# A change to a kernel

A Trainium2 kernel in raw Bass. Each change is traced through the code before it is run; then its result is given, and at the end why.

## The inputs

From the reference program:

~~~python
kernel_name = 'mk_conv_attn_hybrid_d2_conv_nchw256_r2_6672eb'
~~~

The reference program's inputs, by name, type and shape:

~~~text
x: float32 [8, 128, 32, 32]
L0_conv_Wq: float32 [64, 128]
L0_conv_bq: float32 [64]
L0_conv_Wk: float32 [64, 128]
L0_conv_bk: float32 [64]
L0_conv_Wv: float32 [64, 128]
L0_conv_bv: float32 [64]
L0_conv_Wo: float32 [128, 64]
L0_conv_bo: float32 [128]
L1_attn_W_in: float32 [584, 128]
L1_attn_conv_w: float32 [320, 4]
L1_attn_conv_b: float32 [320]
L1_attn_dt_bias: float32 [8]
L1_attn_A_log: float32 [8]
L1_attn_Dp: float32 [8]
L1_attn_gnorm_w: float32 [256]
L1_attn_norm_w: float32 [128]
L1_attn_W_out: float32 [128, 256]
L1_ffn_router_w: float32 [8, 128]
L1_ffn_w1: float32 [8, 128, 128]
L1_ffn_b1: float32 [8, 128]
L1_ffn_w2: float32 [8, 128, 128]
L1_ffn_b2: float32 [8, 128]
~~~

## The kernel

This version passes the check below. Parts that the changes do not touch are left out, as marked.

~~~python
from contextlib import ExitStack
import concourse.bass as bass
from concourse import mybir
ALU = mybir.AluOpType
ACT = mybir.ActivationFunctionType
F32 = mybir.dt.float32
F32R = mybir.dt.float32r
AX_X = mybir.AxisListType.X
# ... lines 9 to 15 stand in the diff
    B, C, N = x.shape
    DK = bqk.shape[0] // 2
    DV = wv.shape[1]
    NT = N // P
    GN_EPS = 1e-5
    R = N // DV
# ... lines 22 to 24 left out
    HD = DI // NH
# ... lines 26 to 32 stand in the diff
    EXPERT_STEPS = 18
    with ExitStack() as ctx:
        def sb(name, shape, dt=F32):
            return ctx.enter_context(nc.sbuf_tensor(name, shape, dt))
        def sem(name):
# ... lines 38 to 48 stand in the diff
        gm = sb("gm", [P, B, 2])
        gvar = sb("gvar", [P, B])
# ... lines 51 to 67 left out
        ones_f = sb("ones_f", [P, P])
# ... lines 69 to 72 left out
        def asb(name, shape, dt=F32):
            return A.enter_context(nc.sbuf_tensor(name, shape, dt))
        def msb(name, shape, dt=F32):
            return M.enter_context(nc.sbuf_tensor(name, shape, dt))
# ... lines 77 to 89 stand in the diff
        o_t = asb("o_t", [P, N])
        o_n = asb("o_n", [P, NT, DV])
# ... lines 92 to 95 left out
        gmean = asb("gmean", [P, P])
        w_qk = asb("w_qk", [P, 2 * DK])
# ... lines 98 to 116 stand in the diff
        dta = msb("dta", [P, NT * NH])
# ... lines 118 to 127 left out
        for u in range(2):
            xs.append(msb(f"xs{u}", [P, NT, DI]))
            zs.append(msb(f"zs{u}", [P, 2, N]))
# ... lines 131 to 137 stand in the diff
        eo = [msb(f"eo{u}", [P, NT * NH]) for u in range(2)]
# ... lines 139 to 147 left out
        srs = msb("srs", [P, NT])
# ... lines 149 to 195 left out
        picture_loaded = sem("picture_loaded")
# ... lines 197 to 217 left out
        pv_product = sem("pv_product")
        o_parts_copied = sem("o_parts_copied")
        o_folded = sem("o_folded")
# ... lines 221 to 226 stand in the diff
        e_weights_split = sem("e_weights_split")
# ... lines 228 to 247 left out
        e_sum_turned = sem("e_sum_turned")
# ... lines 249 to 257 stand in the diff
        m_residual_ready = sem("m_residual_ready")
        m_normed_turned = sem("m_normed_turned")
        m_xh_ready = sem("m_xh_ready")
        m_xl_ready = sem("m_xl_ready")
# ... lines 262 to 274 left out
        m_inner_ready = sem("m_inner_ready")
# ... lines 276 to 294 left out
        m_x_updated = sem("m_x_updated")
        m_dve_step = sem("m_dve_step")
        m_rstd_ready = sem("m_rstd_ready")
        m_gated_ready = sem("m_gated_ready")
        m_squares_summed = sem("m_squares_summed")
# ... lines 300 to 307 left out
        T = ps[:, 4:6, :]
        O = ps[:, 6:8, :]
        lo_banks, hi_banks = ps[:, 0:2, :], ps[:, 2:4, :]
# ... lines 311 to 324 left out
        def by_picture(b, banks):
            return O if isinstance(b, int) and b == 0 else banks
        def attended(engine, body):
            body(0, 0, True, False)
            with engine.Fori(0, B // 2 - 1) as i:
                for odd in range(2):
                    body(2 * i + (1 + odd), 1 - odd, False, False)
            body(B - 1, 1, False, True)
        @block.sync
# ... lines 334 to 340 stand in the diff
                    sp.wait_ge(picture_loaded, 16 * (b + 1))
# ... lines 342 to 397 left out
            with sp.Fori(0, B // 2) as i:
                for u in range(2):
# ... lines 400 to 403 left out
                    sp.sem_inc(out_free, 1)
        @block.gpsimd
        def _(pool):
            nc.gpsimd.memset(decf[:], 0.0)
            nc.gpsimd.memset(neg_one[:], -1.0)
            nc.gpsimd.memset(neg_half[:], -0.5).then_inc(consts_set, 1)
            pool.wait_ge(consts_set, 1)
            for n, (b0, b1) in enumerate(stat_groups):
# ... lines 412 to 428 stand in the diff
                    pool.wait_ge(m_x_gathered, 3 * b + 2)
                if c >= 2 or not isinstance(b, int) or b > 0:
                    pool.wait_ge(m_y_product, NT * b + c - 1)
                nc.gpsimd.tensor_tensor(heads(xdt[c % 2][:]), heads(xs[u][:, c, :]), per_head(dts[u][:, c, :]),
                                        ALU.mult).then_inc(m_xdt_ready, 1)
            def decayed(b, u):
                pool.wait_ge(m_row_factors_spread, 64 * (b + 1))
                pool.sem_inc(wait_carrier, 1)
# ... lines 437 to 449 left out
            def weighted(b, u):
# ... lines 451 to 454 left out
                for c0, c1 in ((0, 4), (4, NT - 1)):
                    nc.gpsimd.tensor_tensor(
                        xw[:, c0:c1, :].rearrange("p c (h d) -> p (c h) d", h=NH),
                        xs[u][:, c0:c1, :].rearrange("p c (h d) -> p (c h) d", h=NH),
                        wend[u][:, c0:c1, :].rearrange("p c (h o) -> p (c h) o", o=1).to_broadcast([P, (c1 - c0) * NH, HD]),
                        ALU.mult).then_inc(m_xw_ready, 1)
# ... lines 461 to 472 stand in the diff
                    if c + 1 < NT:
# ... lines 474 to 490 left out
            def start_sum(b, u):
# ... lines 492 to 494 left out
                nc.gpsimd.tensor_tensor(acc[u][:].rearrange("p t c -> p (t c)"), X[:, b, :],
                                        un[:].rearrange("p t c -> p (t c)"), ALU.add).then_inc(e_sum_started, 1)
            def experts(b, u, first, last):
# ... lines 498 to 505 stand in the diff
            scanned(pool, scan)
# ... lines 507 to 509 left out
        def _(pe):
# ... lines 511 to 515 left out
            def scores(b, u, j, start=False):
# ... lines 517 to 525 left out
                for h in range(2):
                    last = nc.tensor.matmul(S[j % 2][:, h, :], q_b[u][:, j * P:(j + 1) * P],
                                            k_a[u][:, h * BANK:(h + 1) * BANK], start=False, stop=True)
                last.then_inc(scores_ready, 1)
# ... lines 530 to 536 stand in the diff
            def values(b):
# ... lines 538 to 551 left out
            def pv(b, u, h, quarter):
                if quarter == 0:
                    pe.wait_ge(pt_left_ready, NT * b + 4 * (h + 1))
                    pe.wait_ge(pt_right_ready, NT * b + 4 * (h + 1))
                    if h == 0 and not (isinstance(b, int) and b == B - 1):
                        pe.wait_ge(v_ready, b + 2)
# ... lines 558 to 564 stand in the diff
            def fold_parts(b):
# ... lines 566 to 569 left out
# ... lines 570 to 584 stand in the diff
                        if late_pv[quarter] == slot:
# ... lines 586 to 598 left out
            def attend(b, u, first, last):
                for j in range(NT):
                    if j + 2 < NT:
                        scores(b, u, j + 2)
                    elif not last:
                        scores(b + 1, 1 - u, j + 2 - NT)
                    beside(b, u, first, last, j)
                    turn(b, j, start=first)
# ... lines 607 to 616 stand in the diff
                        pe.wait_ge(var_ready, 3)
            def cols(banks, t, w):
                q = BANK // w
                return banks[:, t // q, (t % q) * w:(t % q + 1) * w]
# ... lines 621 to 624 left out
            def group(b, u, g, h):
# ... lines 626 to 631 stand in the diff
                        pe.wait_ge(m_conv_ready, 3 * b + 1)
                r = slice(h * BANK, (h + 1) * BANK)
                last = split((hi_banks, lo_banks, hi_banks)[g][:, h, :], (w_xh[:, g, :], w_xl[:, g, :]),
# ... lines 635 to 660 stand in the diff
                    nc.tensor.matmul(o, xh[:, r], w_dt[:].rearrange("p k h -> p (k h)"), start=True, stop=False)
                    last = nc.tensor.matmul(o, xl[:, r], w_dt[:].rearrange("p k h -> p (k h)"), start=False, stop=True)
                last.then_inc(m_z_product, 1)
            def gates(b, u, g, h):
# ... lines 665 to 676 left out
            def turn_x(b, u, g):
# ... lines 678 to 766 left out
            def scan(b, u, first, last):
                for c in range(NT):
                    if c == 0:
                        decay(b, u, 0, first)
                        if not first:
                            pe.wait_ge(m_gated_ready, NT * b)
# ... lines 773 to 780 stand in the diff
# ... lines 781 to 785 left out
                    if c >= 2 or not first:
                        pe.wait_ge(m_gated_ready, NT * b + c - 1)
# ... lines 788 to 797 left out
                    elif c == 4:
                        pe.wait_ge(e_weights_split, 1)
                        pe.wait_ge(m_x_updated, B - 1)
                        logits(0, 0)
                    elif c == 6:
# ... lines 803 to 812 stand in the diff
                    if at == slot:
                        part(b, u, *of)
# ... lines 815 to 899 left out
            pe.wait_ge(m_xl_ready, 1)
# ... lines 901 to 912 stand in the diff
            pe.wait_ge(m_gated_ready, NT * B)
# ... lines 914 to 922 left out
        def _(act):
# ... lines 924 to 927 left out
            def k_high(b, u):
                nc.scalar.activation(k_a[u][0:DK].rearrange("p (a n) -> p a n", a=2), O[DK:2 * DK],
                                     ACT.Identity, bias=b_qk[DK:2 * DK, 0:1]).then_inc(qk_high_ready, 1)
            def exponentials(b, u, j, start=False):
# ... lines 932 to 934 left out
                nc.scalar.activation(probs[:, j % 2, :].rearrange("p (a n) -> p a n", a=2), S[j % 2], ACT.Exp,
# ... lines 936 to 942 stand in the diff
                act.wait_ge(pv_product, 2 * b + 2)
                nc.scalar.activation(o_t[:].rearrange("p (a n) -> p a n", a=2), O, ACT.Copy).then_inc(o_parts_copied, 1)
# ... lines 945 to 951 left out
            def attend(b, u, first, last):
                for j in range(NT):
                    if j + 1 < NT:
                        exponentials(b, u, j + 1, start=first)
# ... lines 956 to 970 stand in the diff
                    if j == NT - 1 and last:
# ... lines 972 to 999 stand in the diff
                nc.scalar.activation(two(cacc[u][:, g, :]), banks, ACT.Identity, bias=cb[:, g:g + 1],
                                     scale=cw[:, g, DCONV - 1:DCONV]).then_inc(m_tap_ready, 1)
            def steps(b, u):
                act.wait_ge(m_z_product, 3 * b + 1)
                nc.scalar.activation(dtp[:].rearrange("p t k h -> p (t k h)"), lo_banks[:, 0, 0:2 * NT * NH],
                                     ACT.Copy).then_inc(m_dt_copied, 1)
            def silus(b, u):
# ... lines 1007 to 1015 left out
            def softplus(b, u):
# ... lines 1017 to 1032 left out
            def gather_b(b, u):
# ... lines 1034 to 1045 left out
                                     ACT.Exp).then_inc(m_decay_ready, 1)
# ... lines 1047 to 1054 stand in the diff
                    if not last:
# ... lines 1056 to 1064 stand in the diff
                    if not last:
# ... lines 1066 to 1068 left out
                    elif c == 3:
# ... lines 1070 to 1079 stand in the diff
                        part(b, u, *of)
            def token_norm(b):
# ... lines 1082 to 1085 left out
                for t in range(NT):
                    last = nc.scalar.activation(un[:, t, :], X[:, b, t * P:(t + 1) * P], ACT.Identity,
                                                bias=enb[:, t:t + 1], scale=ers[:, t:t + 1])
# ... lines 1089 to 1124 left out
            k_high(0, 0)
# ... lines 1126 to 1132 stand in the diff
            square(B - 1, NT - 1)
            act.wait_ge(m_x_updated, B)
# ... lines 1135 to 1139 left out
        def _(dve):
# ... lines 1141 to 1147 stand in the diff
            own = [0]
            def link(ins):
                own[0] += 1
                ins.then_inc(dve_linked, 1)
# ... lines 1152 to 1165 left out
            def prepare_mamba():
# ... lines 1167 to 1183 left out
                link(nc.vector.tensor_scalar(a_neg[:], a_neg[:], -1.0, None, ALU.mult))
# ... lines 1185 to 1191 stand in the diff
                nc.vector.scalar_tensor_tensor(q_a[u][DK:2 * DK].rearrange("p (a n) -> p a n", a=2), O[0:DK],
                                               b_qk[0:DK, 0:1],
                                               q_a[u][0:DK].bitcast(F32).rearrange("p (a n) -> p a n", a=2),
                                               ALU.add, ALU.subtract).then_inc(qk_low_ready, 1)
# ... lines 1196 to 1201 left out
            def v_parts(b, u):
                dve.wait_ge(v_product, b + 1)
                v_bias = b_v[:].rearrange("p (o v) -> p o v", o=1).to_broadcast([P, NT, DV])
                nc.vector.tensor_tensor(v_f[u][:], O[:, 0, :].rearrange("p (k v) -> p k v", v=DV), v_bias,
                                        ALU.add).then_inc(v_ready, 1)
            def maximum(b, j):
                dve.wait_ge(scores_ready, NT * b + j + 1)
# ... lines 1209 to 1215 stand in the diff
                nc.vector.reciprocal(rinv[:], rsum[u][:]).then_inc(sum_inverse_ready, 1)
                dve.wait_ge(sum_inverse_ready, b + 1)
                dve.wait_ge(o_folded, b + 1)
                nc.vector.tensor_tensor(o_n[:], O[:, 0, :].rearrange("p (k v) -> p k v", v=DV),
                                        rinv[:].rearrange("p (k o) -> p k o", o=1).to_broadcast([P, NT, DV]),
# ... lines 1221 to 1238 stand in the diff
                    if slot == q_low_at:
# ... lines 1240 to 1244 left out
            def attend(b, u, first, last):
                for j in range(NT):
                    if j + 2 < NT:
                        maximum(b, j + 2)
# ... lines 1249 to 1256 stand in the diff
                        own[0] += 1
                        dve.wait_ge(dve_linked, own[0])
                        moments(1)
                    if j == 1 and first:
                        variances(1)
                    if first and 1 <= j < B - 1:
                        aggregated = statistics(j + 1)
                    if first and j == NT - 1:
                        link(aggregated)
                        moments(2)
                        variances(2)
                    if j < NT - 1:
# ... lines 1269 to 1278 stand in the diff
                return t.rearrange("p (h d) -> p h d", h=NH)
            def per_head(t, d=HD):
                return t.rearrange("p (h o) -> p h o", o=1).to_broadcast([t.shape[0], NH, d])
            def tile(t, banks=lo_banks):
                return banks[:, t // 4, (t % 4) * P:(t % 4 + 1) * P]
            def front(b, u):
# ... lines 1285 to 1287 left out
                def step(ins):
# ... lines 1289 to 1310 stand in the diff
                    banks = (hi_banks, lo_banks, hi_banks)[g][0:rows].rearrange("p a n -> p (a n)")
                    if k == 1:
                        dve.wait_ge(m_tap_ready, 3 * b + g + 1)
                    ins = nc.vector.scalar_tensor_tensor(cacc[u][0:rows, g, k:N], banks[:, 0:N - k],
# ... lines 1315 to 1320 left out
                def steps():
                    dve.wait_ge(m_dt_copied, b + 1)
                    step(nc.vector.tensor_tensor(dtr[:], dtp[:, :, 0, :], dtp[:, :, 1, :], ALU.add))
                    step(nc.vector.tensor_tensor(dtr[:], dtr[:],
                                                 dtb[:].rearrange("p (o h) -> p o h", o=1).to_broadcast([P, NT, NH]),
                                                 ALU.add))
                    nc.vector.scalar_tensor_tensor(dta[:], xf, -1.0, xf, ALU.mult,
                                                   ALU.max).then_inc(m_exponent_ready, 1)
                def softplus(half):
# ... lines 1330 to 1342 left out
                def exponents():
# ... lines 1344 to 1352 left out
                def ends():
                    dve.wait_ge(m_factors_ready, b + 1)
                    nc.vector.tensor_tensor(wend[u][:].rearrange("p c h -> p (c h)"), eo[u][:], df,
                                            ALU.mult).then_inc(m_wend_ready, 1)
                def inner():
                    assert n[0] == DVE_FRONT_STEPS, n
                    dve.wait_ge(m_inner_product, b + 1)
                    nc.vector.tensor_tensor(g_sb[u][:], hi_banks.rearrange("p a (t s) -> p (a t) s", s=P),
# ... lines 1361 to 1371 stand in the diff
                                               g_sb[u][:, c:c + 1, :].to_broadcast([P, NH, P]),
                                               ALU.min, ALU.mult).then_inc(m_mix_ready, 1)
            def states(b):
                dve.wait_ge(m_increments_product, b + 1)
                dve.wait_ge(m_decf_ready, 2 * b + 2)
                nc.vector.tensor_tensor_scan(state[:].rearrange("p g d c -> p (g d c)"),
                                             decf[:].rearrange("p g d c -> p (g d c)"),
                                             ps[:, 7, 0:2 * DS * (NT - 1)], 0.0, ALU.mult,
                                             ALU.add).then_inc(m_state_ready, 1)
            def mean_square(b):
                dve.wait_ge(m_squares_summed, b + 1)
                nc.vector.tensor_scalar(sve[:].rearrange("p (k a) -> p a k", a=2), ps[:, 6:8, DI:DI + NT // 2], 1.0 / DI, GN2_EPS, ALU.mult,
                                        ALU.add).then_inc(m_square_mean_ready, 1)
# ... lines 1385 to 1393 stand in the diff
                    if at == slot:
                        part(*of)
            def scan(b, u, first, last):
                if not last:
                    parts = front(b + 1, 1 - u)
                else:
                    statistics, low, largest, places, softmax, weights, turned, biases = scores(0, 0)
# ... lines 1401 to 1441 left out
                def step(ins):
                    n[0] += 1
                    ins.then_inc(e_dve_step, 1)
                    dve.wait_ge(e_dve_step, EXPERT_STEPS * b + n[0])
                def statistics():
                    for t in range(NT):
                        last = nc.vector.bn_stats(est[:, t, :], X[:, b, t * P:(t + 1) * P])
                    step(last)
                    dve.sem_inc(wait_carrier, 1)
                    for t in range(NT):
                        last = nc.vector.bn_aggr(emv[:, t, :], est[:, t, :])
                    step(last)
                    nc.vector.tensor_scalar(eve[:], emv[:, :, 1], LN_EPS, None, ALU.add).then_inc(e_var_ready, 1)
# ... lines 1455 to 1520 left out
            first_parts = front(0, 0)
# ... lines 1522 to 1533 left out
            attended(dve, attend)
# ... lines 1535 to 1547 stand in the diff
def kernel(**inputs):
    import numpy as np
    import concourse.bacc as bacc
    from concourse.bass_utils import run_bass_kernel_spmd as run
# ... lines 1552 to 1563 stand in the diff
    }
# ... lines 1565 to 1604 left out
    for name in _INS:
        v = np.ascontiguousarray(a[name])
        arrays[f"in_{name}"] = v
        args.append(nc.dram_tensor(f"in_{name}", v.shape, mybir.dt.from_np(v.dtype), kind="ExternalInput").ap())
# ... lines 1609 to 1612 left out
~~~

## The check

Each version is built for the chip and then run in the instruction-level simulator with its race detector on. The run must end, and the outputs must be finite and agree with the reference within bounds. A version can fail by a data race, a semaphore race, a deadlock, NaN or inf, wrong values, a read of memory that it has not written, or a refusal by the build. The simulator fills memory that was never written with NaN and refuses most reads of bytes that still belong to an earlier tile.

## Change 1, to the kernel above

~~~diff
--- before.py
+++ after.py
@@ -9,7 +9,7 @@
 AX_XY = mybir.AxisListType.XY
 P = 128
 BANK = 512
-def hybrid_kernel(nc, x, wqk, bqk, wv, bv_rows, wo2, bo, ident, fold, group_mean,
+def hybrid_kernel(nc, x, x_tok, wqk, bqk, wv, bv_rows, wo2, bo, ident, fold, group_mean,
                   wz, wx, norm_w, conv_w, conv_b, dt_bias, a_log, d_skip, wout, gnorm_w,
                   tri, ones, sel_rows, head_rows,
                   router, w1, b1, w2, b2_blocks, iota8, out):
@@ -26,7 +26,7 @@
     DS = 32
     DCONV = conv_w.shape[2]
     LN_EPS = 1e-5
-    DVE_FRONT_STEPS = 18
+    DVE_FRONT_STEPS = 15
     F32_EPS = 2.0 ** -23
     GN2_EPS = 1e-5
     NE = w1.shape[1]
@@ -38,11 +38,17 @@
             return ctx.enter_context(nc.semaphore(name))
         ps = ctx.enter_context(nc.psum_tensor("ps", [P, 8, BANK], F32))
         b_qk = sb("b_qk", [P, 1])
-        b_o = sb("b_o", [P, 1])
         id_f = sb("id_f", [P, P])
         neg_half = sb("neg_half", [P, 2 * NT])
         neg_one = sb("neg_one", [P, NT])
         X = sb("X", [P, B, N])
+        bst = sb("bst", [P, NT, 6])
+        bmv = sb("bmv", [P, NT, 2])
+        bve = sb("bve", [P, 2, NT])
+        nmean = sb("nmean", [P, NT])
+        rs = sb("rs", [P, B, 2, NT])
+        rp1 = sb("rp1", [P, B, NT])
+        rnb = sb("rnb", [P, B, 2, NT])
         gst = sb("gst", [P, B, 2, 6])
         gmv = sb("gmv", [P, B, 2])
         gE = sb("gE", [P, B, 2])
@@ -77,13 +83,13 @@
         q_a, q_b, k_a = [asb("q_a0", [P, N], F32R)], [asb("q_b0", [P, N], F32R)], [asb("k_a0", [P, N], F32R)]
         xn = asb("xn", [P, N])
         v_f = [asb("v_f0", [P, NT, DV])]
-        pt = [asb("pt0", [P, NT, N])]
+        pt = asb("pt", [P, NT, N])
         q_a.append(asb("q_a1", [P, N], F32R))
         q_b.append(asb("q_b1", [P, N], F32R))
         k_a.append(asb("k_a1", [P, N], F32R))
         v_f.append(asb("v_f1", [P, NT, DV]))
         probs = asb("probs", [P, 2, N])
-        pt.append(asb("pt1", [P, NT, N]))
+        xc = asb("xc", [P, B, N])
         nmax = asb("nmax", [P, NT])
         rsum = [asb(f"rsum{u}", [P, NT]) for u in range(2)]
         rinv = asb("rinv", [P, NT])
@@ -98,19 +104,11 @@
         w_v = asb("w_v", [P, DV])
         b_v = asb("b_v", [P, DV])
         w_o = asb("w_o", [P, P])
+        b_o = asb("b_o", [P, P])
         A.close()
-        xc = msb("xc", [P, N])
         xt = msb("xt", [P, NT, P])
         xh = msb("xh", [P, N], F32R)
         xl = msb("xl", [P, N], F32R)
-        bst = msb("bst", [P, NT, 6])
-        bmv = msb("bmv", [P, NT, 2])
-        bve = msb("bve", [P, 2, NT])
-        nmean = msb("nmean", [P, NT])
-        rs = msb("rs", [P, 2, NT])
-        rp1 = msb("rp1", [P, NT])
-        rnb = msb("rnb", [P, 2, NT])
-        res = [msb("res0", [P, NT, P])]
         cacc = [msb("cacc0", [P, 3, N])]
         dtp = msb("dtp", [P, NT, 2, NH])
         dtr = msb("dtr", [P, NT, NH])
@@ -131,7 +129,6 @@
             c_dec.append(msb(f"c_dec{u}", [P, NT, 2, P]))
             b_tok.append(msb(f"b_tok{u}", [P, NT, DS]))
             g_sb.append(msb(f"g_sb{u}", [P, NT, P]))
-        res.append(msb("res1", [P, NT, P]))
         cacc.append(msb("cacc1", [P, 3, N]))
         dts = [msb(f"dts{u}", [P, NT, NH]) for u in range(2)]
         wend = [msb(f"wend{u}", [P, NT, NH]) for u in range(2)]
@@ -221,6 +218,9 @@
         o_normed = sem("o_normed")
         wo_product = sem("wo_product")
         x_updated = sem("x_updated")
+        tokens_loaded = [sem("first_tokens_loaded"), sem("other_tokens_loaded")]
+        x_biased = sem("x_biased")
+        m_moments_step = sem("m_moments_step")
         out_stored = sem("out_stored")
         out_free = sem("out_free")
         e_weights_loaded = sem("e_weights_loaded")
@@ -249,9 +249,7 @@
         e_out_ready = sem("e_out_ready")
         e_dve_step = sem("e_dve_step")
         e_weights_high = sem("e_weights_high")
-        m_x_copied = sem("m_x_copied")
         m_rows_written = sem("m_rows_written")
-        m_tokens_turned = sem("m_tokens_turned")
         m_var_ready = sem("m_var_ready")
         m_scales_ready = sem("m_scales_ready")
         m_normed = sem("m_normed")
@@ -334,7 +332,7 @@
         def _(sp):
             def load_pictures(b0, b1):
                 for b in range(b0, b1):
-                    sp.dma_start(X[:, b, :], x[b]).then_inc(picture_loaded, 16)
+                    sp.dma_start(xc[:, b, :], x[b]).then_inc(picture_loaded, 16)
                     if b == 0:
                         for dst, src in loads[:9]:
                             sp.dma_start(dst[:], src).then_inc(attn_weights_loaded, 16)
@@ -412,17 +410,25 @@
                 pool.wait_ge(var_ready, n + 1)
                 nc.gpsimd.tensor_tensor(grs[:, b0:b1], gvar[:, b0:b1], neg_half[:, b0:b1],
                                         ALU.pow).then_inc(rstd_ready, 1)
+            for b in range(B):
+                if b == 0:
+                    pool.wait_ge(tokens_loaded[0], 16 * 2)
+                elif b == 2:
+                    pool.wait_ge(tokens_loaded[1], 16 * (B - 2))
+                xb = X[:, b, :].rearrange("p (t c) -> p t c", c=P)
+                nc.gpsimd.tensor_tensor(xb, xb, b_o[:].rearrange("p (o c) -> p o c", o=1).to_broadcast([P, NT, P]),
+                                        ALU.add).then_inc(x_biased, 1)
             def heads(t):
                 return t.rearrange("p (h d) -> p h d", h=NH)
             def per_head(t):
                 return t.rearrange("p (h o) -> p h o", o=1).to_broadcast([t.shape[0], NH, HD])
-            def norms(b, u):
+            def norms(b):
                 pool.wait_ge(m_var_ready, b + 1)
-                nc.gpsimd.tensor_tensor(rs[:], bve[:], neg_half[:, 0:2 * NT].rearrange("p (n t) -> p n t", n=2),
+                nc.gpsimd.tensor_tensor(rs[:, b], bve[:], neg_half[:, 0:2 * NT].rearrange("p (n t) -> p n t", n=2),
                                         ALU.pow).then_inc(m_rstd_ready, 1)
                 pool.wait_ge(m_rstd_ready, b + 1)
-                nc.gpsimd.tensor_tensor(rp1[:], rs[:, 0, :], ones_f[:, 0:NT], ALU.add)
-                nc.gpsimd.tensor_tensor(rnb[:], rs[:], nmean[:].rearrange("p (o t) -> p o t", o=1).to_broadcast([P, 2, NT]),
+                nc.gpsimd.tensor_tensor(rp1[:, b], rs[:, b, 0, :], ones_f[:, 0:NT], ALU.add)
+                nc.gpsimd.tensor_tensor(rnb[:, b], rs[:, b], nmean[:].rearrange("p (o t) -> p o t", o=1).to_broadcast([P, 2, NT]),
                                         ALU.mult).then_inc(m_scales_ready, 1)
             def operand(b, u, c):
                 if c == 0:
@@ -461,12 +467,13 @@
             def root(b):
                 pool.wait_ge(m_square_mean_ready, b + 1)
                 nc.gpsimd.tensor_tensor(srs[:], sve[:], neg_half[:, 0:NT], ALU.pow).then_inc(m_rms_ready, 1)
-            root_at, norms_at = 0, 0.5
+            root_at = 0
+            def attend(b, u, first, last):
+                if not first:
+                    norms(b - 1)
             def beside(b, u, first, last, slot):
                 if slot == root_at and not first:
                     root(b - 1)
-                if slot == norms_at and not last:
-                    norms(b + 1, 1 - u)
             def scan(b, u, first, last):
                 for c in range(NT):
                     beside(b, u, first, last, c)
@@ -498,8 +505,8 @@
                 if not last:
                     norm(b + 1, 1 - u)
                     start_sum(b + 1, 1 - u)
-            norms(0, 0)
-            pool.wait_ge(x_updated, 2 * B)
+            attended(pool, attend)
+            norms(B - 1)
             decayed(0, 0)
             operand(0, 0, 0)
             weighted(0, 0)
@@ -530,7 +537,7 @@
             def projections(b):
                 pe.wait_ge(xn_ready, b + 1)
                 if not isinstance(b, int) or b > 1:
-                    pe.wait_ge(x_updated, 2 * (b - 1))
+                    pe.wait_ge(x_updated, b - 1)
                 for h in range(2):
                     last = nc.tensor.matmul(O[:, h, :], w_qk[:], xn[:, h * BANK:(h + 1) * BANK], start=True, stop=True)
                 last.then_inc(qk_product, 1)
@@ -558,7 +565,7 @@
                 for e in range(2):
                     k = 2 * quarter + e
                     last = nc.tensor.matmul(O[e * DV:(e + 1) * DV, h, :], v_f[u][:, k, :],
-                                            pt[u][:, k, h * BANK:(h + 1) * BANK],
+                                            pt[:, k, h * BANK:(h + 1) * BANK],
                                             start=(quarter == 0), stop=(quarter == 3), tile_position=(0, e * DV))
                 if quarter == 3:
                     last.then_inc(pv_product, 1)
@@ -570,15 +577,17 @@
                 last.then_inc(o_folded, 1)
             def out_projection(b):
                 pe.wait_ge(o_normed, b + 1)
-                for e in range(2):
-                    r = slice(64 * e, 64 * e + 64)
-                    last = nc.tensor.matmul(O[:, 1 - e, :], w_o[r, :], o_n[r].rearrange("p j v -> p (j v)"),
-                                            start=True, stop=True)
+                pe.sem_inc(wait_carrier, 1)
+                for j in range(NT):
+                    for e in range(2):
+                        r = slice(64 * e, 64 * e + 64)
+                        last = nc.tensor.matmul(O[r, j // 4, j % 4 * P:(j % 4 + 1) * P], o_n[r, j, :], w_o[r, :],
+                                                start=True, stop=True, tile_position=(64 * e, 64 * e))
                 last.then_inc(wo_product, 1)
             late_pv = [0.5, 0.5, 1, 1]
             fold_at, out_at = 1.5, 2.5
-            projections_at, values_at = 3, 5
-            early_pv = [6, 6.5, 7, 7.5]
+            projections_at, values_at = 3, 5.5
+            early_pv = [6.5, 7, 7, 7.5]
             def beside(b, u, first, last, slot):
                 if not first:
                     for quarter in range(4):
@@ -607,10 +616,8 @@
                     beside(b, u, first, last, j + 0.5)
                     if j == 1 and first:
                         group_means(1)
-                    if j == 3 and last:
-                        pe.wait_ge(x_updated, 2 * b)
-                        turn_in(0)
                     if j == 6 and last:
+                        pe.wait_ge(x_updated, b)
                         turn_normed(0, 0)
                     if j == 7 and first:
                         group_means(2)
@@ -626,6 +633,8 @@
                 if h == 0:
                     if g == 0:
                         pe.wait_ge(m_xl_ready, b + 1)
+                        if not isinstance(b, int) or b > 1:
+                            pe.wait_ge(m_x_updated, b - 1)
                     elif g == 1:
                         pe.wait_ge(m_dt_copied, b + 1)
                     else:
@@ -635,26 +644,15 @@
                              (xh[:, r], xl[:, r]))
                 if h == 1:
                     last.then_inc(m_group_product, 1)
-            def turn_in(b):
-                pe.wait_ge(m_x_copied, b + 1)
+            def turn_normed(b, u):
+                pe.wait_ge(m_normed, b + 1)
                 if not isinstance(b, int) or b > 0:
                     pe.wait_ge(m_x_gathered, 3 * b)
                 for t in range(NT):
-                    last = nc.tensor.transpose(cols(by_picture(b, lo_banks), t, P), xc[:, t * P:(t + 1) * P], id_f[:])
-                last.then_inc(m_tokens_turned, 1)
-            def turn_normed(b, u):
-                pe.wait_ge(m_normed, b + 1)
-                if isinstance(b, int) and b == 0:
-                    pe.wait_ge(m_residual_ready, 1)
-                else:
-                    pe.wait_ge(m_inner_ready, b)
-                if not isinstance(b, int) or b > 1:
-                    pe.wait_ge(m_x_updated, b - 1)
-                for t in range(NT):
-                    last = nc.tensor.transpose(cols(by_picture(b, hi_banks), t, P), xt[:, t, :], id_f[:])
+                    last = nc.tensor.transpose(cols(by_picture(b, lo_banks), t, P), xt[:, t, :], id_f[:])
                 last.then_inc(m_normed_turned, 1)
             def steps(b, u):
-                pe.wait_ge(m_residual_ready, b + 1)
+                pe.wait_ge(m_xl_ready, b + 1)
                 for t in range(NT):
                     r = slice(t * P, (t + 1) * P)
                     o = lo_banks[:, 0, 2 * t * NH:2 * (t + 1) * NH]
@@ -773,8 +771,6 @@
                             sum_of_squares(b - 1, NT - 2)
                             sum_of_squares(b - 1, NT - 1)
                             out_product(b - 1)
-                        if not last:
-                            turn_in(b + 1)
                     if not last:
                         pieces(b + 1, 1 - u, c - 0.25)
                     if c + 1 < NT:
@@ -803,10 +799,10 @@
                         turn_weights(0, 0)
                     elif c == 7:
                         second_biases(0)
-            pe_parts = [(turn_normed, (), 1.5), (group, (0, 0), 3), (group, (0, 1), 3), (steps, (), 3),
-                        (group, (1, 0), 3.5), (group, (1, 1), 3.5), (group, (2, 0), 4.5),
-                        (group, (2, 1), 4.5), (cumulate, (), 5), (gates, (0, 0), 6), (gates, (0, 1), 6),
-                        (gates, (1, 0), 6), (gates, (1, 1), 6), (turn_x, (0,), 6), (turn_x, (1,), 6),
+            pe_parts = [(turn_normed, (), 0.5), (steps, (), 1.5), (group, (0, 0), 1.5), (group, (0, 1), 1.5),
+                        (group, (1, 0), 2), (group, (1, 1), 2), (group, (2, 0), 3.5),
+                        (group, (2, 1), 3.5), (cumulate, (), 4.5), (gates, (0, 0), 5), (gates, (0, 1), 5),
+                        (gates, (1, 0), 5.5), (gates, (1, 1), 5.5), (turn_x, (0,), 6), (turn_x, (1,), 6.5),
                         (turn_b, (), 6.75), (inner_products, (), 7.5)]
             def pieces(b, u, slot):
                 for part, of, at in pe_parts:
@@ -901,12 +897,14 @@
             for h in range(2):
                 for quarter in range(4):
                     pv(B - 1, 1, h, quarter)
+            steps(0, 0)
             for h in range(2):
                 group(0, 0, 0, h)
             fold_parts(B - 1)
-            steps(0, 0)
+            for h in range(2):
+                group(0, 0, 1, h)
             out_projection(B - 1)
-            for part, of, _ in pe_parts[4:]:
+            for part, of, _ in pe_parts[6:]:
                 part(0, 0, *of)
             pe.wait_ge(attention_done, 1)
             scanned(pe, scan)
@@ -936,7 +934,7 @@
                                      bias=nmax[:, j:j + 1], accum_out=rsum[u][:, j:j + 1]).then_inc(probs_ready, 1)
             def left_turned(b, u, j):
                 act.wait_ge(probs_turned, 2 * (NT * b + j) + 1)
-                nc.scalar.activation(pt[u][:, 0:4, j * P:(j + 1) * P], T[:, 0, :].rearrange("p (k n) -> p k n", n=P),
+                nc.scalar.activation(pt[:, 0:4, j * P:(j + 1) * P], T[:, 0, :].rearrange("p (k n) -> p k n", n=P),
                                      ACT.Copy).then_inc(pt_left_ready, 1)
             o_copy_at, q_high_at, k_high_at = 1, 3.5, 4
             def copy_o(b):
@@ -956,15 +954,16 @@
                     elif not last:
                         exponentials(b + 1, 1 - u, 0)
                     beside(b, u, first, last, j)
-                    if not first and j == 0:
-                        act.wait_ge(pv_product, 2 * b - 1)
+                    if not first and j in (0, 4):
+                        act.wait_ge(pv_product, 2 * b - 1 + j // 4)
                     left_turned(b, u, j)
+                    if first and j in (2, 6):
+                        for k in range(2) if j == 2 else range(2, B):
+                            nc.scalar.dma_start(X[:, k, :], x_tok[k]).then_inc(tokens_loaded[j // 4], 16)
                     beside(b, u, first, last, j + 0.5)
                     if j == 0 and last:
                         act.wait_ge(mamba_weights_loaded, 16 * (len(loads) - 9 + 2))
                         nc.scalar.activation(a_neg[:], a_neg[:], ACT.Exp).then_inc(a_exp_ready, 1)
-                    if j == 2 and last:
-                        fetch(0, 0)
                     if j == 5 and last:
                         normed(0, 0)
                         shortcut(0, 0)
@@ -972,28 +971,24 @@
                         high(0, 0)
             def two(t):
                 return t.rearrange("p (a n) -> p a n", a=2)
-            def fetch(b, u):
-                if not isinstance(b, int) or b > 0:
-                    act.wait_ge(m_tokens_turned, b)
-                nc.scalar.activation(xc[:], X[:, b, :], ACT.Copy).then_inc(m_x_copied, 1)
             def normed(b, u):
                 act.wait_ge(m_scales_ready, b + 1)
+                if not isinstance(b, int) or b > 0:
+                    act.wait_ge(m_normed_turned, b)
                 for t in range(NT):
-                    last = nc.scalar.activation(xt[:, t, :], by_picture(b, lo_banks)[:, t // 4, (t % 4) * P:(t % 4 + 1) * P],
-                                                ACT.Identity, bias=rnb[:, 1, t:t + 1], scale=rs[:, 1, t:t + 1])
+                    last = nc.scalar.activation(xt[:, t, :], X[:, b, t * P:(t + 1) * P], ACT.Identity,
+                                                bias=rnb[:, b, 1, t:t + 1], scale=rs[:, b, 1, t:t + 1])
                 last.then_inc(m_normed, 1)
             def shortcut(b, u):
                 act.wait_ge(m_normed, b + 1)
-                if not isinstance(b, int) or b > 1:
-                    act.wait_ge(m_x_updated, b - 1)
-                    act.wait_ge(m_gated_ready, NT * (b - 1))
                 for t in range(NT):
-                    last = nc.scalar.activation(res[u][:, t, :], by_picture(b, lo_banks)[:, t // 4, (t % 4) * P:(t % 4 + 1) * P],
-                                                ACT.Identity, bias=rnb[:, 0, t:t + 1], scale=rp1[:, t:t + 1])
+                    xb = X[:, b, t * P:(t + 1) * P]
+                    last = nc.scalar.activation(xb, xb, ACT.Identity, bias=rnb[:, b, 0, t:t + 1],
+                                                scale=rp1[:, b, t:t + 1])
                 last.then_inc(m_residual_ready, 1)
             def high(b, u):
                 act.wait_ge(m_normed_turned, b + 1)
-                nc.scalar.activation(two(xh[:]), by_picture(b, hi_banks), ACT.Copy).then_inc(m_xh_ready, 1)
+                nc.scalar.activation(two(xh[:]), by_picture(b, lo_banks), ACT.Copy).then_inc(m_xh_ready, 1)
             def tap(b, u, g):
                 banks = (hi_banks, lo_banks, hi_banks)[g]
                 act.wait_ge(m_group_product, 3 * b + g + 1)
@@ -1047,8 +1042,6 @@
             def scan(b, u, first, last):
                 for c in range(NT):
                     if c == 0:
-                        if not last:
-                            pieces(b + 1, 1 - u, c)
                         if not first:
                             square(b - 1, NT - 1)
                         decays(b, 0, first)
@@ -1056,9 +1049,7 @@
                         pieces(b + 1, 1 - u, c - 0.25)
                     if c + 1 < NT:
                         decays(b, c + 1, first)
-                    if c == 1 and not first:
-                        act.wait_ge(m_squares_summed, b)
-                    if c >= 1 and not last:
+                    if not last:
                         pieces(b + 1, 1 - u, c)
                     if c >= 1:
                         square(b, c - 1)
@@ -1070,10 +1061,9 @@
                         token_high(0, 0)
                     elif c == 5:
                         gate_exponentials(0)
-            act_parts = [(fetch, (), 0), (normed, (), 1.5), (high, (), 2), (shortcut, (), 2.5),
-                         (steps, (), 3), (tap, (0,), 3), (softplus, (), 4.75), (tap, (1,), 4.75),
-                         (factors, (), 5), (tap, (2,), 5), (silus, (), 6), (gather_x, (), 7),
-                         (gather_b, (), 7.5)]
+            act_parts = [(normed, (), -0.25), (high, (), 1), (shortcut, (), 3), (steps, (), 1.5), (tap, (0,), 2),
+                         (softplus, (), 2), (tap, (1,), 2.5), (tap, (2,), 3.5), (factors, (), 4.75),
+                         (silus, (), 5.5), (gather_x, (), 6.5), (gather_b, (), 7)]
             def pieces(b, u, slot):
                 for part, of, at in act_parts:
                     if at == slot:
@@ -1126,7 +1116,7 @@
             exponentials(0, 0, 0, start=True)
             attended(act, attend)
             copy_o(B - 1)
-            for part, of, _ in act_parts[4:]:
+            for part, of, _ in act_parts[3:]:
                 part(0, 0, *of)
             act.wait_ge(attention_done, 1)
             scanned(act, scan)
@@ -1141,7 +1131,7 @@
             def statistics(b):
                 dve.wait_ge(picture_loaded, 16 * (b + 1))
                 for h in range(2):
-                    last = nc.vector.bn_stats(gst[:, b, h, :], X[:, b, h * BANK:(h + 1) * BANK])
+                    last = nc.vector.bn_stats(gst[:, b, h, :], xc[:, b, h * BANK:(h + 1) * BANK])
                 last.then_inc(bn_halves_ready, 1)
                 dve.wait_ge(bn_halves_ready, b + 1)
                 return nc.vector.bn_aggr(gmv[:, b, :], gst[:, b, :, :].rearrange("p h s -> p (h s)"))
@@ -1185,7 +1175,7 @@
             def normalize(b, n):
                 dve.wait_ge(rstd_ready, n + 1)
                 nc.vector.tensor_scalar(xn[:].rearrange("p (r c) -> p r c", r=R),
-                                        X[:, b, :].rearrange("p (c r) -> p r c", r=R), gm[:, b, 0:1],
+                                        xc[:, b, :].rearrange("p (c r) -> p r c", r=R), gm[:, b, 0:1],
                                         grs[:, bass.ds(b, 1)], ALU.subtract, ALU.mult).then_inc(xn_ready, 1)
             def q_low(b, u):
                 dve.wait_ge(qk_high_ready, 2 * b + 1)
@@ -1209,7 +1199,7 @@
                 nc.vector.tensor_reduce(nmax[:, j:j + 1], S[j % 2], AX_XY, ALU.max, negate=True).then_inc(max_ready, 1)
             def right_turned(b, u, j):
                 dve.wait_ge(probs_turned, 2 * (NT * b + j) + 2)
-                nc.vector.tensor_copy(pt[u][:, 4:8, j * P:(j + 1) * P],
+                nc.vector.tensor_copy(pt[:, 4:8, j * P:(j + 1) * P],
                                       T[:, 1, :].rearrange("p (k n) -> p k n", n=P)).then_inc(pt_right_ready, 1)
             def divide(b, u):
                 dve.wait_ge(probs_ready, NT * b + NT)
@@ -1221,18 +1211,38 @@
                                         ALU.mult).then_inc(o_normed, 1)
             def residual(b):
                 dve.wait_ge(wo_product, b + 1)
-                for e in range(2):
-                    xe = X[:, b, :].rearrange("p (j e v) -> p e j v", e=2, v=DV)[:, e]
-                    nc.vector.scalar_tensor_tensor(xe, O[:, 1 - e, :].rearrange("p (j v) -> p j v", v=DV),
-                                                   b_o[:, 0:1], xe, ALU.add, ALU.add).then_inc(x_updated, 1)
-            divide_at, residual_at = 1.5, 2.5
-            normalize_at, q_low_at, k_low_at, v_at = 1.5, 4, 4.5, 5.5
+                dve.wait_ge(x_biased, b + 1)
+                xb = X[:, b, :].rearrange("p (a n) -> p a n", a=2)
+                nc.vector.tensor_tensor(xb, O, xb, ALU.add).then_inc(x_updated, 1)
+            def token_moments(b):
+                def step(ins, k):
+                    ins.then_inc(m_moments_step, 1)
+                    dve.wait_ge(m_moments_step, 3 * b + k)
+                dve.wait_ge(x_updated, b + 1)
+                dve.sem_inc(wait_carrier, 1)
+                for t in range(NT):
+                    last = nc.vector.bn_stats(bst[:, t, :], X[:, b, t * P:(t + 1) * P])
+                step(last, 1)
+                dve.sem_inc(wait_carrier, 1)
+                for t in range(NT):
+                    last = nc.vector.bn_aggr(bmv[:, t, :], bst[:, t, :])
+                step(last, 2)
+                if not isinstance(b, int) or b > 0:
+                    dve.wait_ge(m_scales_ready, b)
+                nc.vector.tensor_scalar(nmean[:], bmv[:, :, 0], -1.0, None, ALU.mult)
+                step(nc.vector.tensor_scalar(bve[:, 0, :], bmv[:, :, 1], LN_EPS, None, ALU.add), 3)
+                nc.vector.scalar_tensor_tensor(bve[:, 1, :], bve[:, 0, :], F32_EPS, bmv[:, :, 1],
+                                               ALU.mult, ALU.add).then_inc(m_var_ready, 1)
+            divide_at, residual_at, moments_at = 1.5, 2.5, 3.5
+            normalize_at, q_low_at, k_low_at, v_at = 1.5, 4, 4.5, 6
             def beside(b, u, first, last, slot):
                 if not first:
                     if slot == divide_at:
                         divide(b - 1, 1 - u)
                     if slot == residual_at:
                         residual(b - 1)
+                    if slot == moments_at:
+                        token_moments(b - 1)
                 if not last:
                     if slot == normalize_at:
                         normalize(b + 1, 1 if first else 2)
@@ -1249,8 +1259,8 @@
                     elif not last:
                         maximum(b + 1, j + 2 - NT)
                     beside(b, u, first, last, j)
-                    if not first and j == 0:
-                        dve.wait_ge(pv_product, 2 * b - 1)
+                    if not first and j in (0, 4):
+                        dve.wait_ge(pv_product, 2 * b - 1 + j // 4)
                     right_turned(b, u, j)
                     if j == 0 and first:
                         statistics(1).then_inc(dve_linked, 1)
@@ -1269,10 +1279,8 @@
                         beside(b, u, first, last, j + 0.5)
                     if j == 3 and last:
                         prepare_mamba()
-                    if j == 4 and last:
+                    if j == NT - 1 and last:
                         first_parts[0][0]()
-                    if j == NT - 1 and last:
-                        first_parts[1][0]()
             def two(t):
                 return t.rearrange("p (a n) -> p a n", a=2)
             def heads(t):
@@ -1289,22 +1297,9 @@
                     n[0] += 1
                     ins.then_inc(m_dve_step, 1)
                     dve.wait_ge(m_dve_step, DVE_FRONT_STEPS * b + n[0])
-                def statistics():
-                    dve.wait_ge(m_tokens_turned, b + 1)
-                    for t in range(NT):
-                        last = nc.vector.bn_stats(bst[:, t, :], tile(t, by_picture(b, lo_banks)))
-                    step(last)
-                    dve.sem_inc(wait_carrier, 1)
-                    for t in range(NT):
-                        last = nc.vector.bn_aggr(bmv[:, t, :], bst[:, t, :])
-                    step(last)
-                    nc.vector.tensor_scalar(nmean[:], bmv[:, :, 0], -1.0, None, ALU.mult)
-                    step(nc.vector.tensor_scalar(bve[:, 0, :], bmv[:, :, 1], LN_EPS, None, ALU.add))
-                    nc.vector.scalar_tensor_tensor(bve[:, 1, :], bve[:, 0, :], F32_EPS, bmv[:, :, 1],
-                                                   ALU.mult, ALU.add).then_inc(m_var_ready, 1)
                 def low():
                     dve.wait_ge(m_xh_ready, b + 1)
-                    nc.vector.tensor_tensor(two(xl[:]), by_picture(b, hi_banks), two(xh[:].bitcast(F32)),
+                    nc.vector.tensor_tensor(two(xl[:]), by_picture(b, lo_banks), two(xh[:].bitcast(F32)),
                                             ALU.subtract).then_inc(m_xl_ready, 1)
                 def conv(g, k):
                     rows = P if g < 2 else 2 * DS
@@ -1361,11 +1356,10 @@
                                             tri_f[:].rearrange("p (o s) -> p o s", o=1).to_broadcast([P, NT, P]),
                                             ALU.mult).then_inc(m_inner_ready, 1)
                     dve.wait_ge(m_inner_ready, b + 1)
-                return [(statistics, (), -0.25), (low, (), 2), (conv, (0, 1), 3.5), (conv, (0, 2), 3.5),
-                        (conv, (0, 3), 3.5), (steps, (), 3.5), (conv, (1, 1), 4), (conv, (1, 2), 4),
-                        (conv, (1, 3), 4), (softplus, (0,), 4.5), (softplus, (1,), 4.5),
-                        (exponents, (), 4.5), (conv, (2, 1), 5), (conv, (2, 2), 5), (conv, (2, 3), 5),
-                        (ends, (), 7), (inner, (), 7.5)]
+                return [(low, (), 1), (steps, (), 1.5), (conv, (0, 1), 2), (conv, (0, 2), 2),
+                        (conv, (0, 3), 2), (softplus, (0,), 2.5), (softplus, (1,), 2.5), (conv, (1, 1), 3),
+                        (conv, (1, 2), 3), (conv, (1, 3), 3), (conv, (2, 1), 4), (exponents, (), 4.5),
+                        (conv, (2, 2), 4.5), (conv, (2, 3), 4.5), (ends, (), 5), (inner, (), 7.5)]
             def mixed(b, u, c):
                 dve.wait_ge(m_decay_ready, NT * b + c + 1)
                 nc.vector.scalar_tensor_tensor(mix[c % 2][:], dcy[c % 2][:], 1.0,
@@ -1385,9 +1379,11 @@
             def output(b, u):
                 dve.wait_ge(m_rms_ready, b + 1)
                 dve.wait_ge(m_out_product, b + 1)
+                dve.wait_ge(m_residual_ready, b + 1)
                 for c in range(NT):
                     last = nc.vector.scalar_tensor_tensor(X[:, b, c * P:(c + 1) * P], tile(c, hi_banks),
-                                                          srs[:, c:c + 1], res[u][:, c, :], ALU.mult, ALU.add)
+                                                          srs[:, c:c + 1], X[:, b, c * P:(c + 1) * P],
+                                                          ALU.mult, ALU.add)
                 last.then_inc(m_x_updated, 1)
             def run_at(parts, slot):
                 for part, of, at in parts:
@@ -1535,13 +1531,14 @@
             divide(B - 1, 1)
             residual(B - 1)
             dve.sem_inc(attention_done, 1)
-            for part, of, _ in first_parts[2:]:
+            token_moments(B - 1)
+            for part, of, _ in first_parts[1:]:
                 part(*of)
             scanned(dve, scan)
             mean_square(B - 1)
             output(B - 1, 1)
             scanned(dve, experts)
-_INS = ['x', 'wqk', 'bqk', 'wv', 'bv_rows', 'wo2', 'bo', 'ident', 'fold', 'group_mean',
+_INS = ['x', 'x_tok', 'wqk', 'bqk', 'wv', 'bv_rows', 'wo2', 'bo', 'ident', 'fold', 'group_mean',
         'wz', 'wx', 'norm_w', 'conv_w', 'conv_b', 'dt_bias', 'a_log', 'd_skip', 'wout', 'gnorm_w',
         'tri', 'ones', 'sel_rows', 'head_rows',
         'router', 'w1', 'b1', 'w2', 'b2_blocks', 'iota8']
@@ -1552,12 +1549,13 @@
     g = {k: np.asarray(v) for k, v in inputs.items()}
     a = {
         "x": g["x"].reshape(8, 128, 1024),
+        "x_tok": g["x"].reshape(8, 128, 8, 128).transpose(0, 3, 2, 1).reshape(8, 128, 1024),
         "wqk": np.concatenate([g["L0_conv_Wq"].T, g["L0_conv_Wk"].T], 1),
         "bqk": np.concatenate([g["L0_conv_bq"], g["L0_conv_bk"]])[:, None],
         "wv": g["L0_conv_Wv"].T,
         "bv_rows": np.broadcast_to(g["L0_conv_bv"], (128, 64)),
         "wo2": np.concatenate([g["L0_conv_Wo"].T] * 2, 0),
-        "bo": g["L0_conv_bo"][:, None],
+        "bo": np.broadcast_to(g["L0_conv_bo"], (128, 128)),
         "ident": np.eye(128, dtype=np.float32),
         "fold": np.tile(np.eye(64, dtype=np.float32), (2, 1)),
         "group_mean": np.kron(np.eye(32), np.full((4, 4), 0.25)).astype(np.float32),
~~~

### Trace

**Step 1. The hunks in order.**
- Signature, `_INS` and host dict: `x_tok` is added, and `bo` becomes [128,128].
- `DVE_FRONT_STEPS` goes from 18 to 15.
- `bst, bmv, bve, nmean, rs, rp1, rnb` leave stack M and become persistent. The last three `rs, rp1, rnb` gain a picture index.
- `b_o` and `xc` [P,B,N] enter stack A. `pt` becomes single. `xc`, `res0` and `res1` leave M.
- Semaphores `tokens_loaded`, `x_biased`, `m_moments_step` are new. `m_x_copied` and `m_tokens_turned` go.
- SP loads pictures into `xc`; ACT loads `X` from `x_tok`.
- Pool adds `b_o` to `X`, and runs `norms(b - 1)` inside attention.
- PE: `x_updated` counts once per picture, `out_projection` is transposed, `turn_in` is removed, part slots move.
- ACT: `fetch` is removed, `normed` reads `X`, `shortcut` works in place on `X`.
- DVE: new `residual` and `token_moments`; `statistics` is removed from `front`; `output` reads `X`.

**Step 2. Step count.** The removed `statistics` in `front` called `step` three times: after stats, after aggr and on `bve[:, 0, :]`. 18 − 3 = 15, and the assertion in `inner` holds. Moving parts does not alter the count.

**Step 3. Layout of `X` and the projection.** `x_tok` gives [b, p, t, c] = x[c, t*128+p]. The old output put (j, e, v) at position 128j+64e+v. The new matmul takes `o_n[r, j, :]` as [64,64] and `w_o[r, :]` as [64,128], giving row 64e+v, column c in block j. With t=j and p=64e+v the positions agree. Blocks j=0..3 lie in bank 6 and j=4..7 in bank 7, matching `(a n)` in `residual`. The row tiles at 0 and 64 write disjoint quadrants (partitions 0-63 and 64-127). The Trainium skill's PSUM page reports the measured collision per bank and quadrant, though it also quotes a vendor sentence forbidding row tiles to share a bank. A small doubt stays. Each matmul starts and stops its own block, so cleared bits lose nothing.

**Step 4. Single `pt`.** Does picture b overwrite columns that `pv(b-1)` still reads? Quarter 3 of h=0 brings `pv_product` to 2b−1, and of h=1 to 2b. The writers wait for `2 * b - 1 + j // 4` at j=0 and j=4: 2b−1 before columns 0-511, 2b before 512-1023. For b=1 these are 1 and 2, for b=7 they are 13 and 14. Early pv ends at slot 7.5 of b−1 and late pv at slot 1, both before the waits block PE. No cycle.

**Step 5. O banks.** `values` at 5.5, `v_parts` at 6, first early pv at 6.5, which waits for `v_ready, b + 2`. `projections(b+1)` at 3 waits for `x_updated` b, given by `residual(b-1)` at 2.5. In the last attention `turn_normed` waits for 7, reached by `residual(6)`. The final pv follows `pe.wait_ge(m_xl_ready, 1)`, so `high` and `low` have read O.

**Step 6. Aliases of A and M.** If the printed order starts A, `xt`, `xh`, `xl` cover `q_a0`, `q_b0`, `k_a0`, idle for b=7. `cacc0` spans 12-24 KiB, over `xn`, `v_f0` and the start of `pt` (18-50 KiB). Its first tap follows `copy_o(B - 1)`, which waits for `pv_product` 16. M shrinks by over 12 KiB, while persistent memory grows by under 2 KiB. For M no sum is needed.

**Step 7. Token loads.** j=2 loads k=0,1 on semaphore 0, total 32. j=6 loads k=2..7 on semaphore 1, total 96. Pool waits for exactly these, and DVE waits for `x_biased, b + 1` before its residual. `b_o` has no wait on Pool, but the tokens are issued by ACT after turned probabilities, hence after the attention weights were used. The exact count in that wait is left out.

**Step 8. `token_moments`.** `bve` and `nmean` are rewritten only after `m_scales_ready, b`. `bst` and `bmv` are guarded by `m_moments_step` 3b+1..3 and `x_updated`. With b=0 the values are 1,2,3; with b=7 they are 22,23,24. Sound.

**Step 9. `norms` moved earlier: who wrote its operands?** It reads `bve`, `neg_half`, `nmean`, and `ones_f[:, 0:NT]`. `neg_half` is set under `consts_set`. `ones_f` comes from input `ones`. The names between `'x_tok'` and `'wz'` in `_INS` are nine: wqk, bqk, wv, bv_rows, wo2, bo, ident, fold, group_mean. They match `loads[:9]` on `attn_weights_loaded`, so `ones` falls among the rest, on `mamba_weights_loaded`. The list itself is left out.

**Step 10. The old order for that read.** `norms(0, 0)` waited for `m_var_ready` 1. That came from `statistics`, after `m_tokens_turned`, after `m_x_copied`, after ACT's `fetch(0, 0)` at j=2 of the last picture. ACT had already passed `act.wait_ge(mamba_weights_loaded, 16 * (len(loads) - 9 + 2))` at j=0. The load was thus ordered through four engines.

**Step 11. The new order.** Pool runs `norms(0)` in `attend(1)`. `m_var_ready` 1 comes from `token_moments(0)` in DVE's slot 3.5 of picture 1, after `x_updated` 1, `wo_product` 1 and `x_biased` 1. Those rest on pictures, attention weights and tokens. ACT's wait for the later weights is still under `j == 0 and last`, picture 7. Pool's own printed waits ahead of its attention loop are `consts_set`, `var_ready`, `tokens_loaded`. Nothing printed orders the DMA write of `ones_f` before the read for pictures 0 to 5. The data may well have landed, so values can be right, but the pair is unordered.

**Step 12. Scan, briefly.** `group(b+1, 0)` reuses the hi banks: `m_x_updated` b covers `output(b-1)`, and for picture 1 `m_xl_ready` 2 follows `inner(0)` on DVE. `turn_normed` waits for `m_x_gathered` 3b. `shortcut` follows `m_normed`, and `output` waits for `m_residual_ready`. In the tail, `steps`, group 0, fold, group 1 and projection meet ACT's and DVE's order without a cycle.

**Step 13. Weighing.** Layout, counts, `pt` reuse and bank reuse close. The fault met first is the `ones_f` read in `norms`, whose only ordering went away with `fetch` and `turn_in`. It would be reported as an unordered DMA write and Pool read. An earlier hidden wait, or `ones` among the first nine loads, would save it. The row-tile sharing is a lesser doubt. The forecast is a data race.

Verdict before the run: it fails with a data race (chance of passing: 30 in 100).

### Result

The version passed the check. It also gave the right result on a Trainium2 chip.

## Why change 1 passed

A near version deadlocked:

~~~text
DeadlockException: Deadlock detected!
simulate(): machine quiescent with 32 timeline(s) still parked — deadlock:
  core 0 I-129: parked on SemWait { wait: SyncWait { sync_type: semaphore, id: 180, ant_name: Some("m_rows_ready"), wait_mode: sem_ge_imm, wait_value: Some(1), wait_reg: None }, receive_overhead_ns: 0 }
  core 0 I-1564: parked on SemWait { wait: SyncWait { sync_type: semaphore, id: 209, ant_name: Some("m_dt_copied"), wait_mode: sem_ge_imm, wait_value: Some(1), wait_reg: None }, receive_overhead_ns: 29 }
[cut]
~~~

From that version to this one:

~~~diff
--- before.py
+++ after.py
@@ -1117,5 +1117,5 @@
             attended(act, attend)
             copy_o(B - 1)
-            for part, of, _ in act_parts[4:]:
+            for part, of, _ in act_parts[3:]:
                 part(0, 0, *of)
             act.wait_ge(attention_done, 1)
~~~

The break point is the tail between attention and scan, where each engine must resume its part list exactly where the last picture's attention left it.

The new `act_parts` begins with `normed`, `high`, `shortcut`, then `steps`. ACT calls the first three under `last`, so `for part, of, _ in act_parts[3:]:` resumes at `steps`. PE calls `turn_normed`, `steps` and groups 0 and 1 by hand and resumes at `pe_parts[6:]`, which is `(group, (2, 0), 3.5)`. DVE has run `low` and resumes at `first_parts[1:]`.

The near version had `act_parts[4:]`. That skips `steps(0, 0)`, whose activation into `dtp` increments `m_dt_copied`. It runs for no other picture before the scan. The message shows a `SemWait` on `m_dt_copied` with value 1. The printed waits of that form are PE's `pe.wait_ge(m_dt_copied, b + 1)` in group 1 and DVE's in `steps`. The message does not name the engine. The other parked wait shown, `m_rows_ready` 1, is likely downstream.

The rule comes from the code and the message: a wait needs an increment that some engine actually issues. The chip gave the right result for this version.

The trace in hindsight. Step 11 went wrong, and with it the forecast in step 13; step 10 reads the removed path correctly from the printed lines. Step 9 took `ones_f` to be filled under `mamba_weights_loaded`, and step 11 called `nc.gpsimd.tensor_tensor(rp1[:, b], rs[:, b, 0, :], ones_f[:, 0:NT], ALU.add)` unordered. The position of `ones` in `loads` was inferred from `_INS`, and the absence of a printed wait was treated as proof that none exists. The race detector reported nothing. Which line orders that read is not printed, so the lost path shown in step 10 supported a doubt only.

Step 12 dismissed the tail in one sentence and never visited `act_parts[3:]`. Counting the new list against the calls `normed(0, 0)`, `shortcut(0, 0)` and `high(0, 0)` would have shown that index 3 is `steps`, and that the old `[4:]` had to move because `fetch` left the list. The same count closes `pe_parts[6:]` and `first_parts[1:]`.

Step 3's row-tile doubt is lessened by the Trainium skill's PSUM page: the collision measured between row tiles was within one bank and quadrant, and the two tiles here write disjoint quadrants. The page reports no measurement of row tiles in different quadrants of one bank, but the chip run gave the right result.

To carry over. When parts leave or move within a list that a prologue runs partly by hand, recount on every engine which entries were already called and check that the slice index starts at the next one. A wait whose printed path vanished is a doubt to weigh, not a proven race.
